# Fourier-layer convolution tower followed by an attention and gated-expert tail

A Trainium2 kernel in raw Bass, and a series of changes to it. Each change is traced through the code, then its result is given.

The tower takes 16 pairs of images through a pixel projection and four layers; each layer adds a truncated Fourier path (`rows_forward`, `columns_forward`, `mix`, `columns_back`) to a four-tap convolution and applies a leaky activation. The tensor engine writes all matmuls into eight PSUM banks, the scalar engine adds biases and makes the high parts of split float32 values, and the vector engine transposes, makes low parts and activates. GpSimd stores each pair's activations to DRAM, and the sync engine loads inputs, weights and halos. Each engine runs its own stream over the pairs with buffers alternating by `k`, and counting semaphores such as `s_acc`, `s_x`, `s_xt`, `s_fx`, `s_ft`, `s_fy` and `s_spec` order every hand-over. A second block then computes the attention and expert tail from the stored tower output.

## The inputs

The reference program's inputs, by name, type and shape:

~~~text
x: float32 [32, 64, 64, 3]
L0_tok_input_grid: float32 [64, 64, 2]
L0_tok_P_w: float32 [5, 32]
L0_tok_P_b: float32 [32]
L0_tok_spec_wr: float32 [4, 32, 32, 16, 16]
L0_tok_spec_wi: float32 [4, 32, 32, 16, 16]
L0_tok_conv_w: float32 [4, 32, 32, 3, 3]
L0_tok_conv_b: float32 [4, 32]
L0_tok_Q1_w: float32 [32, 32]
L0_tok_Q1_b: float32 [32]
L0_tok_Q2_w: float32 [32, 1]
L0_tok_Q2_b: float32 [1]
L0_attn_W: float32 [64, 64]
L0_ffn_hl_w: float32 [4, 16, 64]
L0_ffn_hl_b: float32 [4, 16]
L0_ffn_wq: float32 [4, 4, 16, 16]
L0_ffn_wk: float32 [4, 16, 16]
L0_ffn_wv: float32 [4, 16, 16]
L0_ffn_gate_w: float32 [4, 4, 64]
L0_ffn_gate_b: float32 [4, 4]
L0_ffn_ln_g: float32 [16]
L0_ffn_ln_b: float32 [16]
L0_ffn_fc1_w: float32 [16, 16]
L0_ffn_fc1_b: float32 [16]
L0_ffn_fc2_w: float32 [16, 16]
L0_ffn_fc2_b: float32 [16]
L0_ffn_fnorm_g: float32 [16]
L0_ffn_fnorm_b: float32 [16]
L0_ffn_fgate_w: float32 [4, 64]
~~~

## The kernel

This version passes the check below. Parts that the changes do not touch are left out, as marked.

~~~python
from contextlib import ExitStack
import numpy as np
import concourse.bass as bass
from concourse import mybir
F32 = mybir.dt.float32
F32R = mybir.dt.float32r
ALU = mybir.AluOpType
ACT = mybir.ActivationFunctionType
AX = mybir.AxisListType
ds = bass.ds
B, H, W = 32, 64, 64
C = 32
NL = 4
MODES = 16
G = 32
PITCH = G + 1
ROW = 2 * PITCH
AREA = PITCH * ROW
PAIRS = B // 2
HALF = G * G // 2
XIN = 20
def dft_constants():
# ... lines 23 to 26 left out
    ix = np.zeros((4, 2, 2, 4, 2, 2, 2, 2, G))
    k, g = np.arange(MODES), np.arange(G)
    for s in range(2):
        a = th * np.outer(2 * g + s, k)
# ... lines 31 to 60 left out
def build(nc, xin_d, pw_d, pb_d, dft_d, spec_d, conv_d, convb_d, q1w_d, q1b_d, q2w_d, q2b_d, tail_d, onehot_d, causal_d, out_d):
    x_d = nc.dram_tensor("activations", [PAIRS, 128, G * ROW], F32, kind="Internal").ap()
    h_d = nc.dram_tensor("tower_out", [PAIRS, 4, 2 * G * G], F32, kind="Internal").ap()
    build_tower(nc, xin_d, pw_d, pb_d, dft_d, spec_d, conv_d, convb_d, q1w_d, q1b_d, q2w_d, q2b_d, x_d, h_d)
    build_tail(nc, h_d, tail_d, onehot_d, causal_d, out_d)
def build_tower(nc, xin_d, pw_d, pb_d, dft_d, spec_d, conv_d, convb_d, q1w_d, q1b_d, q2w_d, q2b_d, x_d, h_d):
    with ExitStack() as ctx:
        def sb(name, shape, dt=F32):
            return ctx.enter_context(nc.sbuf_tensor(name, shape, dt))
        def sem(name):
            return ctx.enter_context(nc.semaphore(name))
        dft = sb("dft", [128, 960])
        ex = dft[:, 0:64]
        ey = dft[:, 64:192].rearrange("p (a n) -> p a n", a=2)
        iy = dft[:, 192:704].rearrange("p (m n) -> p m n", m=4)
        ix = dft[:, 704:960].rearrange("p (s n) -> p s n", s=2)
        pw = sb("pw", [128, 128])
        pb = sb("pb", [128, 1])
        q1w = sb("q1w", [128, 128])
# ... lines 80 to 87 left out
        shared = sb("shared", [128, 4 * B * C])
        xin = shared[:].rearrange("p (k m n) -> p k m n", k=2, m=2)
        x_now = sb("x_now", [128, 2, 2 * G, PITCH])
        halo = sb("halo", [128, AREA])
        halo_hi = sb("halo_hi", [128, 2, AREA], F32R)
        halo_lo = sb("halo_lo", [128, 2, AREA], F32R)
        xin_part = [halo_hi[:, k, 0:2 * G * G].rearrange("p (m n) -> p m n", m=2) for k in range(2)]
        pw_part = sb("pw_part", [128, 128], F32R)
        xt = sb("xt", [128, 2 * G, C])
        ft = sb("ft", [128, 2 * MODES, C])
        spec = sb("spec", [128, 4, 2 * MODES, 4, B])
        wspec = sb("wspec", [128, 4 * MODES, 3, C])
        zt = shared[:].rearrange("p (k b o) -> p k b o", k=4, b=B)
        vt = sb("vt", [128, 2, 16, 2, C])
        biased = sb("biased", [128, 2, HALF])
        hbiased = ft[:].rearrange("p a c -> p (a c)").rearrange("p (u n) -> p u n", u=2)
        hid = xt[:].rearrange("p i c -> p (i c)").rearrange("p (u n) -> p u n", u=4)
        h_now = sb("h_now", [128, 2, HALF])
        psum = ctx.enter_context(nc.psum_tensor("psum", [128, 8, HALF], F32))
        acc = [psum[:, 0, :], psum[:, 1, :]]
        vp = psum[:, 2:4, :].rearrange("p a b -> p (a b)")
        fxp = psum[:, 4:6, :]
        ap_ = psum[:, 6, 0:256]
        yp = psum[:, 7, :]
        zp = psum[:, :, :].rearrange("p a b -> p (a b)")
        s_const = sem("s_const")
        s_const2 = sem("s_const2")
        s_zero = sem("s_zero")
        s_past = sem("s_past")
        s_zhalo = sem("s_zhalo")
        s_zxin = sem("s_zxin")
        s_zspec = [sem("s_zspec0"), sem("s_zspec1")]
        s_xin = [sem("s_xin0"), sem("s_xin1")]
        s_pw = sem("s_pw")
        s_xhi = sem("s_xhi")
        s_xlo = sem("s_xlo")
        s_acc = sem("s_acc")
        s_bias = sem("s_bias")
        s_x = sem("s_x")
        s_store = [sem("s_store0"), sem("s_store1")]
        s_raw = sem("s_raw")
        s_hi = sem("s_hi")
        s_lo = sem("s_lo")
        s_xt = sem("s_xt")
        s_fx = sem("s_fx")
        s_ft = sem("s_ft")
        s_fy = sem("s_fy")
# ... lines 135 to 151 left out
        parts = [slice(0, AREA // 2), slice(AREA // 2, AREA)]
        def reached(eng, which, n):
            if not (isinstance(n, int) and n <= 0):
                eng.wait_ge(which, n)
        def over_pairs(eng, pair, after=None):
            pair(0, 0, True)
            pair(1, 1, False)
            with eng.Fori(1, PAIRS // 2) as it:
                pair(it * 2, 0, False)
                pair(it * 2 + 1, 1, False)
        def over_layers(eng, layer):
            with eng.Fori(0, NL - 1) as l:
                layer(l, False)
            layer(NL - 1, True)
        @block.sync
        def _(sp):
            for dst, src in ((pw[:], pw_d), (pb[:], pb_d), (dft[:], dft_d)):
                sp.dma_start(dst, src).then_inc(s_const, 16)
            sp.wait_ge(s_zxin, 2)
            def load_pair(p, k):
                for g in range(4):
                    sp.dma_start(xin[32 * g:32 * g + XIN, k], xin_d[:, ds(p * 2, 2), :]).then_inc(s_xin[k], 16)
            load_pair(0, 0)
            load_pair(1, 1)
            for dst, src in ((q1w[:], q1w_d), (q1b[:], q1b_d), (q2w[:], q2w_d), (q2b[:], q2b_d),
                             (conv_bias[:], convb_d)):
                sp.dma_start(dst, src).then_inc(s_const2, 16)
            sp.dma_start(wspec[:, :, 1:3, :], spec_d[0]).then_inc(s_w, 16)
            sp.dma_start(conv_stage[:], conv_d[0]).then_inc(s_cw, 16)
            with sp.Fori(1, PAIRS // 2) as it:
                for k in range(2):
                    sp.wait_ge(s_xhi, it * 2 + (k - 1))
                    sp.wait_ge(s_xlo, it * 2 + (k - 1))
                    load_pair(it * 2 + k, k)
            def load_halo(p):
                for s in range(2):
                    for r in range(2):
                        n = G * ROW - (s and r)
                        off = r * ROW + s
                        d = (1 - s) * 64 + (1 - r) * 32
                        g = s * 64 + r * 32
                        sp.dma_start(halo[d:d + 32, off:off + n],
                                     x_d[ds(p, 1), g:g + 32, 0:n].rearrange("a p n -> (a p) n")
                                     ).then_inc(s_raw, 16)
            def layer(l, last):
                for k in range(2):
                    sp.wait_ge(s_store[k], (l + 1) * (16 * PAIRS // 2))
                sp.sem_inc(s_past, 1)
                sp.wait_ge(s_acc, (l + 1) * (4 * PAIRS))
                sp.wait_ge(s_zhalo, 1)
                load_halo(0)
                if not last:
                    sp.wait_ge(s_mix, l + 1)
                    sp.dma_start(wspec[:, :, 1:3, :],
                                 spec_d[ds(l + 1, 1)].rearrange("a p n t o -> (a p) n t o")).then_inc(s_w, 16)
                    sp.wait_ge(s_cwlo, l + 1)
                    sp.wait_ge(s_cwhi, l + 1)
                    sp.dma_start(conv_stage[:],
                                 conv_d[ds(l + 1, 1)].rearrange("a p s n -> (a p) s n")).then_inc(s_cw, 16)
                with sp.Fori(1, PAIRS) as p:
                    sp.wait_ge(s_hi, l * B + p * 2)
                    sp.wait_ge(s_lo, l * B + p * 2)
                    load_halo(p)
            over_layers(sp, layer)
        @block.gpsimd
        def _(pool):
            nc.gpsimd.memset(xin[:, 0], 0.0).then_inc(s_zxin, 1)
            nc.gpsimd.memset(x_now[:, :, :, G:PITCH], 0.0).then_inc(s_zero, 1)
            nc.gpsimd.memset(halo[:], 0.0).then_inc(s_zhalo, 1)
            def store_pair(T, p, k):
                pool.wait_ge(s_x, T * 4 + 4)
                pool.dma_start(x_d[ds(p, 1)].rearrange("a p n -> (a p) n"),
                               x_now[:, k].rearrange("p i j -> p (i j)")).then_inc(s_store[k], 16)
            def negate(l):
                pool.wait_ge(s_w, (l + 1) * 16)
                pool.sem_inc(s_past, 1)
                nc.gpsimd.tensor_scalar(wspec[:, :, 0, :], wspec[:, :, 2, :], -1.0, None,
                                        ALU.mult).then_inc(s_neg, 1)
            def input_lo(p, k):
                pool.wait_ge(s_xhi, p + 1)
                reached(pool, s_xlo, p)
                nc.gpsimd.tensor_tensor(xin_part[k][64:128], xin[64:128, k], xin_part[k][64:128].bitcast(F32),
                                        ALU.subtract).then_inc(s_xlo, 1)
            pool.wait_ge(s_zhalo, 1)
            pool.wait_ge(s_zero, 1)
            input_lo(0, 0)
            input_lo(1, 1)
            pool.wait_ge(s_xlo, 2)
            nc.gpsimd.memset(spec[:, :, 0:MODES], 0.0).then_inc(s_zspec[0], 1)
            pool.wait_ge(s_zspec[0], 1)
            store_pair(0, 0, 0)
            with pool.Fori(1, PAIRS // 2) as it:
                for k in range(2):
                    input_lo(it * 2 + k, k)
                    store_pair(it * 2 + (k - 1), it * 2 + (k - 1), 1 - k)
            store_pair(PAIRS - 1, PAIRS - 1, 1)
            negate(0)
            with pool.Fori(0, NL - 1) as l:
                negate(l + 1)
                with pool.Fori(0, PAIRS // 2) as it:
                    for k in range(2):
                        store_pair(l * PAIRS + (it * 2 + (k + PAIRS)), it * 2 + k, k)
            with pool.Fori(0, PAIRS // 2) as it:
                for k in range(2):
                    pool.wait_ge(s_h, it * 2 + k + 1)
                    for u in range(4):
                        pool.dma_start(h_d[ds(it * 2 + k, 1), :, HALF * u:HALF * u + HALF]
                                       .rearrange("a p n -> (a p) n"),
                                       h_now[32 * u:32 * u + 4, k, :]).then_inc(s_hst[k], 16)
            for k in range(2):
                pool.wait_ge(s_hst[k], PAIRS // 2 * 4 * 16)
                pool.wait_ge(s_store[k], NL * PAIRS // 2 * 16)
        @block.tensor
        def _(pe):
            mm = nc.tensor.matmul
            def rows_forward(T):
                pe.wait_ge(s_xt, T * 2 + 2)
                reached(pe, s_ft, T)
                for m in range(2):
                    for h in range(2):
                        z = mm(fxp[64 * m:64 * m + 64, h, :], ex, xt[:, 32 * h + m:32 * h + 32:2, :],
                               start=True, stop=True)
                z.then_inc(s_fx, 1)
            def columns_forward(T):
                pe.wait_ge(s_ft, T + 1)
                reached(pe, s_spec, T)
                for kyb in range(4):
                    for ri in range(2):
                        for h in range(2):
                            k0 = ri * MODES + 4 * kyb + 2 * h
                            z = mm(ap_[64 * h:64 * h + 64, 64 * kyb:64 * kyb + 64],
                                   ft[:, k0:k0 + 2, :].rearrange("p a c -> p (a c)"), ey[:, ri, :],
                                   start=(ri == 0), stop=(ri == 1))
                z.then_inc(s_fy, 1)
            def project(T, k, first):
                pe.wait_ge(s_xlo, T + 1)
                for u in range(4):
                    if not (first and u < 2):
                        pe.wait_ge(s_x, T * 4 + (u - 1))
                    mm(acc[u % 2], pw_part[:], xin_part[k][:, :, 256 * u:256 * u + 256].rearrange("p m (i j) -> p i m j", j=G),
                       start=True, stop=True).then_inc(s_acc, 1)
                    if u == 1 and not first:
                        rows_forward(T - 1)
                if not first:
                    columns_forward(T - 1)
            pe.wait_ge(s_const, 16 * 3)
            pe.wait_ge(s_pw, 2)
            over_pairs(pe, project)
            rows_forward(PAIRS - 1)
            columns_forward(PAIRS - 1)
            pe.wait_ge(s_const2, 16 * 5)
            def mix(l):
                pe.wait_ge(s_spec, (l + 1) * PAIRS)
                pe.wait_ge(s_neg, l + 1)
                pe.wait_ge(s_x, (l + 1) * (4 * PAIRS))
                pe.sem_inc(s_past, 1)
                for kx in range(MODES):
                    for im in range(2):
                        col = (2 * kx + im) * 128
                        for ri in range(2):
                            for kyb in range(4):
                                z = mm(zp[32 * kyb:32 * kyb + 32, col:col + 128],
                                       wspec[:, kyb * MODES + kx, 1 + im - ri, :],
                                       spec[:, kyb, 2 * kx + ri].rearrange("p q b -> p (q b)"),
                                       start=(ri == 0), stop=(ri == 1))
                z.then_inc(s_mix, 1)
            def columns_back(l, p):
                for m in range(4):
                    z = mm(vp[:, 256 * m:256 * m + 256], iy[:, m, :],
                           zt[:, :, ds(p * 2, 2), :].rearrange("p k b o -> p k (b o)"), start=True, stop=True)
                z.then_inc(s_v, 1)
            def conv_units(l, p, k, units):
                T = l * PAIRS + p
                for u in units:
                    pe.wait_ge(s_x, T * 4 + (4 * PAIRS + u - 1))
                    if u == 0:
                        pe.wait_ge(s_hi, T * 2 + 2)
                        pe.wait_ge(s_lo, T * 2 + 2)
                    first = True
                    for wts, img in ((conv_hi, halo_hi), (conv_lo, halo_hi), (conv_hi, halo_lo)):
                        grid = img[:, k].rearrange("p (i j) -> p i j", j=PITCH)
                        for t in range(4):
                            di, dj = t // 2, t % 2
                            mm(acc[u % 2], wts[:, t, :], grid[:, 16 * u + 2 * di:16 * u + 2 * di + 16, dj:dj + G],
                               start=first, stop=False, skip_group_check=True)
                            first = False
                    if u == 0:
                        pe.wait_ge(s_vt, T + 1)
                    for ih in range(4):
                        for s in range(2):
                            z = mm(acc[u % 2][64 * s:64 * s + 64, 128 * ih:128 * ih + 128],
                                   vt[:, k, 4 * u + ih].rearrange("p r o -> p (r o)"), ix[:, s, :],
                                   start=False, stop=True, skip_group_check=True)
                    z.then_inc(s_acc, 1)
            def head_hidden(p, k):
                for u in range(4):
                    pe.wait_ge(s_x, p * 4 + (NL * PAIRS * 4 + u + 1))
                    if u >= 2:
                        pe.wait_ge(s_hid, p * 4 + (u - 1))
                    mm(fxp[:, u % 2, :], q1w[:], x_now[:, k, 16 * u:16 * u + 16, 0:G],
                       start=True, stop=True).then_inc(s_h1, 1)
            def head_out(p):
                pe.wait_ge(s_hid, p * 4 + 4)
                reached(pe, s_h, p)
                for u in range(4):
                    z = mm(yp[32 * u:32 * u + 4, :], q2w[:], hid[:, u, :], start=True, stop=True)
                z.then_inc(s_y, 1)
            def layer(l, last):
# ... lines 360 to 362 left out
                pe.wait_ge(s_cwlo, l + 1)
                def pair(p, k, first):
                    columns_back(l, p)
                    conv_units(l, p, k, (0, 1))
                    if last and not first:
                        head_hidden(p - 1, 1 - k)
                    elif not first:
                        rows_forward(l * PAIRS + p + (PAIRS - 1))
                    conv_units(l, p, k, (2, 3))
                    if last and not first:
                        head_out(p - 1)
                    elif not first:
                        columns_forward(l * PAIRS + p + (PAIRS - 1))
                over_pairs(pe, pair)
                if last:
                    head_hidden(PAIRS - 1, 1)
                    head_out(PAIRS - 1)
                else:
                    rows_forward(l * PAIRS + (2 * PAIRS - 1))
                    columns_forward(l * PAIRS + (2 * PAIRS - 1))
            over_layers(pe, layer)
        @block.scalar
        def _(act):
            copy = nc.scalar.activation
            def spectrum(T, b):
                act.wait_ge(s_fy, T + 1)
                for q in range(4):
                    g = slice(32 * q, 32 * q + 32)
                    z = copy(spec[g, :, :, q, ds(b, 2)],
                             ap_[g, :].rearrange("p (k b f) -> p k f b", k=4, b=2), ACT.Identity)
                z.then_inc(s_spec, 1)
            def input_hi(p, k, after):
                act.wait_ge(s_xin[k], (p + (2 - k)) * 32)
                if after:
                    act.wait_ge(s_acc, p * 4 - 4)
                copy(xin_part[k], xin[:, k], ACT.Identity).then_inc(s_xhi, 1)
            def project(T, k, first, more=True):
                for u in range(4):
                    act.wait_ge(s_acc, T * 4 + u + 1)
                    if u == 0 and not (isinstance(T, int) and T < 2):
                        act.wait_ge(s_store[k], (T - k) * 8)
                        act.wait_ge(s_xt, T * 2 - 2)
                    copy(x_now[:, k, 16 * u:16 * u + 16, 0:G],
                         acc[u % 2].rearrange("p (i j) -> p i j", j=G), ACT.Identity,
                         bias=pb[:]).then_inc(s_x, 1)
                if more:
                    input_hi(T + 2, k, True)
                if not first:
                    spectrum(T - 1, T * 2 - 2)
            act.wait_ge(s_const, 16 * 3)
            copy(pw_part[:], pw[:], ACT.Identity).then_inc(s_pw, 1)
            act.wait_ge(s_zxin, 2)
            input_hi(0, 0, False)
            input_hi(1, 1, False)
            act.wait_ge(s_zero, 1)
            project(0, 0, True)
            for z in s_zspec:
                act.wait_ge(z, 1)
            project(1, 1, False)
            with act.Fori(1, PAIRS // 2 - 1) as it:
                project(it * 2, 0, False)
                project(it * 2 + 1, 1, False)
            project(PAIRS - 2, 0, False, more=False)
            project(PAIRS - 1, 1, False, more=False)
            spectrum(PAIRS - 1, B - 2)
            act.wait_ge(s_const2, 16 * 5)
            def split_hi(T, k, m):
                act.wait_ge(s_raw, (T + 1) * 64)
                act.wait_ge(s_acc, T * 4 + (4 * PAIRS - 4))
                copy(halo_hi[:, k, parts[m]], halo[:, parts[m]], ACT.Identity).then_inc(s_hi, 1)
            def add_bias(T, u):
                act.wait_ge(s_acc, T * 4 + (4 * PAIRS + u + 1))
                copy(biased[:, u % 2, :], acc[u % 2], ACT.Identity, bias=bias_now[:]).then_inc(s_bias, 1)
            def head_bias(p, u):
                act.wait_ge(s_h1, p * 4 + u + 1)
                copy(hbiased[:, u % 2, :], fxp[:, u % 2, :], ACT.Identity, bias=q1b[:]).then_inc(s_h1b, 1)
            def head_read(p, k, early):
                act.wait_ge(s_y, p + 1)
                if not early:
                    act.wait_ge(s_hst[k], (p - k) * 32)
                for u in range(4):
                    z = copy(h_now[32 * u:32 * u + 4, k, :], yp[32 * u:32 * u + 4, :], ACT.Identity,
                             bias=q2b[32 * u:32 * u + 4, :])
                z.then_inc(s_h, 1)
            def layer(l, last):
# ... lines 448 to 453 left out
                def pair(p, k, first, more=True):
                    T = l * PAIRS + p
                    add_bias(T, 0)
                    add_bias(T, 1)
                    if last and not first:
                        for u in range(4):
                            head_bias(p - 1, u)
                    if more:
                        split_hi(T + 1, 1 - k, 0)
                    add_bias(T, 2)
                    add_bias(T, 3)
                    if more:
                        split_hi(T + 1, 1 - k, 1)
                    if last and not first:
                        head_read(p - 1, 1 - k, isinstance(p, int) and p < 3)
                    elif not first:
                        spectrum(T + (PAIRS - 1), p * 2 - 2)
                pair(0, 0, True)
                pair(1, 1, False)
                with act.Fori(1, PAIRS // 2 - 1) as it:
                    pair(it * 2, 0, False)
                    pair(it * 2 + 1, 1, False)
                pair(PAIRS - 2, 0, False)
                pair(PAIRS - 1, 1, False, more=False)
                if last:
                    for u in range(4):
                        head_bias(PAIRS - 1, u)
                    head_read(PAIRS - 1, 1, False)
                else:
                    spectrum(l * PAIRS + (2 * PAIRS - 1), B - 2)
            over_layers(act, layer)
        @block.vector
        def _(dve):
            vec = nc.vector
            vec.memset(xin[:, 1], 0.0).then_inc(s_zxin, 1)
            def turn_x(T, k, h):
                dve.wait_ge(s_x, T * 4 + 2 * h + 2)
                reached(dve, s_fx, T)
                vec.transpose(xt[:, 32 * h:32 * h + 32, :],
                              x_now[:, k, 32 * h:32 * h + 32, 0:G]).then_inc(s_xt, 1)
            def turn_rows(T):
                dve.wait_ge(s_fx, T + 1)
                reached(dve, s_fy, T)
                vec.transpose(ft[:].rearrange("p k c -> p c k"),
                              fxp.rearrange("p a b -> p (a b)").rearrange("p (i c) -> p c i", c=C)
                              ).then_inc(s_ft, 1)
            def project(T, k, first):
                turn_x(T, k, 0)
                if not first:
                    turn_rows(T - 1)
                turn_x(T, k, 1)
            dve.wait_ge(s_const, 16 * 3)
            dve.wait_ge(s_pw, 1)
            for g in (32, 96):
                z = vec.tensor_tensor(pw_part[g:g + 32, :], pw[g:g + 32, :], pw_part[g:g + 32, :].bitcast(F32),
                                      ALU.subtract)
            z.then_inc(s_pw, 1)
            project(0, 0, True)
            vec.memset(spec[:, :, MODES:2 * MODES], 0.0).then_inc(s_zspec[1], 1)
            project(1, 1, False)
            with dve.Fori(1, PAIRS // 2) as it:
                project(it * 2, 0, False)
                project(it * 2 + 1, 1, False)
            turn_rows(PAIRS - 1)
            def split_lo(T, k, m):
                dve.wait_ge(s_hi, T * 2 + m + 1)
                dve.wait_ge(s_acc, T * 4 + (4 * PAIRS - 4))
                vec.tensor_tensor(halo_lo[:, k, parts[m]], halo[:, parts[m]], halo_hi[:, k, parts[m]].bitcast(F32),
                                  ALU.subtract).then_inc(s_lo, 1)
            def leaky(out, src, **kw):
                return vec.scalar_tensor_tensor(out=out, in0=src, scalar=0.01, in1=src, op0=ALU.mult, op1=ALU.max)
            def activate(T, l, last, p, k, u):
                dve.wait_ge(s_bias, T * 4 + u + 1)
                if u == 0:
                    early = isinstance(p, int) and p < 2
                    if not last or early:
                        dve.wait_ge(s_store[k], (T + (PAIRS - k)) * 8)
                    else:
                        dve.wait_ge(s_h1, p * 4 - 4)
                leaky(x_now[:, k, 16 * u:16 * u + 16, 0:G],
                      biased[:, u % 2, :].rearrange("p (i j) -> p i j", j=G)).then_inc(s_x, 1)
            def head_activate(p, u):
                dve.wait_ge(s_h1b, p * 4 + u + 1)
                reached(dve, s_y, p)
                leaky(hid[:, u, :], hbiased[:, u % 2, :]).then_inc(s_hid, 1)
            dve.wait_ge(s_const2, 16 * 5)
            def layer(l, last):
                dve.wait_ge(s_cwhi, l + 1)
                vec.tensor_copy(bias_now[:], conv_bias[:, ds(l, 1)])
                vec.tensor_tensor(conv_lo[:], conv_stage[:], conv_hi[:].bitcast(F32),
                                  ALU.subtract).then_inc(s_cwlo, 1)
                split_lo(l * PAIRS, 0, 0)
                split_lo(l * PAIRS, 0, 1)
# ... lines 547 to 550 left out
                def pair(p, k, first, more=True):
                    T = l * PAIRS + p
                    dve.wait_ge(s_v, T + 1)
                    dve.wait_ge(s_acc, T * 4 + (4 * PAIRS - 4))
                    vec.transpose(vt[:, k].rearrange("p h r o -> p (h r) o").rearrange("p y o -> p o y"),
                                  vp.rearrange("p (f o) -> p o f", o=C)).then_inc(s_vt, 1)
                    activate(T, l, last, p, k, 0)
                    activate(T, l, last, p, k, 1)
                    if not last:
                        turn_x(T + PAIRS, k, 0)
                        if not first:
                            turn_rows(T + (PAIRS - 1))
                    elif not first:
                        for u in range(4):
                            head_activate(p - 1, u)
                    if more:
                        split_lo(T + 1, 1 - k, 0)
                    activate(T, l, last, p, k, 2)
                    activate(T, l, last, p, k, 3)
                    if more:
                        split_lo(T + 1, 1 - k, 1)
                    if not last:
                        turn_x(T + PAIRS, k, 1)
                pair(0, 0, True)
                pair(1, 1, False)
                with dve.Fori(1, PAIRS // 2 - 1) as it:
                    pair(it * 2, 0, False)
                    pair(it * 2 + 1, 1, False)
                pair(PAIRS - 2, 0, False)
                pair(PAIRS - 1, 1, False, more=False)
                if last:
                    for u in range(4):
                        head_activate(PAIRS - 1, u)
                else:
                    turn_rows(l * PAIRS + (2 * PAIRS - 1))
            over_layers(dve, layer)
NH, NE, D = 4, 4, 16
TOKENS = B * H // 128 * W
NEG = -1e30
TAIL = [("ident", 128), ("w_attn", 128), ("hl", 128), ("hl_b", 1), ("wq", 256), ("wk", 64), ("wvi", 128),
        ("kmask", 4), ("vmask", 4), ("gate", 32), ("gate_b", 16), ("fc1", 128), ("fc1_b", D), ("fc2", 128),
        ("fc2_b", D), ("ln_g", D), ("ln_b", D), ("fnorm_g", D), ("fnorm_b", D), ("fgate", 8), ("fold", 64)]
def build_tail(nc, h_d, tail_d, onehot_d, causal_d, out_d):
    with ExitStack() as ctx:
        def sb(name, shape, dt=F32):
            return ctx.enter_context(nc.sbuf_tensor(name, shape, dt))
        def sem(name):
            return ctx.enter_context(nc.semaphore(name))
# ... lines 599 to 628 left out
        psum = ctx.enter_context(nc.psum_tensor("t_psum", [128, 8, 512], F32))
# ... lines 630 to 669 left out
        s_stored = sem("t_stored")
        def reached(eng, which, n):
            if n > 0:
                eng.wait_ge(which, n)
        block = ctx.enter_context(nc.Block())
        CHUNK = 8
        @block.sync
        def _(sp):
            for b2 in range(2):
                for s in range(2):
                    for r in range(2):
                        rows = slice(64 * b2 + r, 64 * b2 + 64, 2)
                        sp.dma_start(h_in[rows, :, s, :],
                                     h_d[:, 2 * s + r, :].rearrange("b (i m j) -> i b m j", m=2, j=G)[:, :, b2, :]
                                     ).then_inc(s_load, 16)
            sp.dma_start(consts[:], tail_d).then_inc(s_const, 16)
            sp.dma_start(lq[64:128].rearrange("p b e s -> p b (e s)"), onehot_d).then_inc(s_const, 16)
            sp.dma_start(kr[64:128].rearrange("p b n t -> p b (n t)"), causal_d).then_inc(s_const, 16)
            sp.wait_ge(s_out, 1)
            for b2 in range(2):
                sp.dma_start(out_d[b2:B:2].rearrange("b y x -> y b x"),
                             h1[64 * b2:64 * b2 + 64]).then_inc(s_stored, 16)
            sp.wait_ge(s_stored, 32)
        @block.gpsimd
        def _(pool):
            nc.gpsimd.memset(ebd[:], 0.0).then_inc(s_zero, 1)
        @block.tensor
        def _(pe):
            mm = nc.tensor.matmul
            def turn(src, n, free=None):
                pe.wait_ge(s_norm, n)
                if free:
                    pe.wait_ge(*free)
                for k in range(8):
                    t = nc.tensor.transpose(bank(0, 2)[:, 128 * k:128 * k + 128],
                                            src[:, 2 * k:2 * k + 2, :].rearrange("p a b -> p (a b)"), ident)
                t.then_inc(s_turn, 1)
                pe.wait_ge(s_turned, n)
# ... lines 708 to 729 left out
            for k in range(4):
                mm(bank(2 + k)[0:64, :], c["hl"][:, 64 * (k // 2):64 * (k // 2) + 64],
                   zT[:, 4 * (k % 2):4 * (k % 2) + 4, :], start=True, stop=True).then_inc(s_mm, 1)
            pe.wait_ge(s_mc, 4)
            toks = lambda k: sxT[:, CHUNK * k:CHUNK * k + CHUNK, :]
            for k in range(4):
                for e in range(NE):
# ... lines 737 to 739 left out
                    mm(bank((6 + e) % 8)[0:64, :], c["wq"][0:64, 64 * e:64 * e + 64], toks(k),
                       start=True, stop=True).then_inc(s_mm, 1)
                mm(bank(2 + k)[0:64, :], c["wk"][0:64, :], toks(k), start=True, stop=True).then_inc(s_mm, 1)
            pe.wait_ge(s_vc, 4)
            for k in range(8):
# ... lines 745 to 810 left out
            def root(n, m):
                act.wait_ge(s_var, n)
                copy(small[:, 3, 0:m], small[:, 2, 0:m], ACT.Sqrt).then_inc(s_std, 1)
            def turned(n):
                act.wait_ge(s_turn, n)
                copy(zT[:].rearrange("p a b -> p (a b)"), bank(0, 2), ACT.Identity).then_inc(s_turned, 1)
# ... lines 817 to 870 left out
        def _(dve):
            vec = nc.vector
            chain = [0]
            def link(ins):
                chain[0] += 1
                ins.then_inc(s_dve, 1)
                dve.wait_ge(s_dve, chain[0])
            def wide(a, n):
                return a.unsqueeze(2).to_broadcast([128, a.shape[1], n])
            def normalise(src, out, n, m, eps, count, last=True):
                total, mean, var, root, inv = (small[:, k, 0:m] for k in range(5))
                cen = xc[:].rearrange("p a b -> p (a b)").rearrange("p (m n) -> p m n", n=n)
# ... lines 883 to 895 left out
            def link_free(ins):
                link(ins)
# ... lines 898 to 935 left out
            for i in range(B + 2):
                if i < B:
# ... lines 938 to 942 left out
                    vec.tensor_tensor(dif[:, i % 2, :].rearrange("p (a t) -> p a t", t=H), s4,
                                      wide(small[:, i % 2, 0:8], H), ALU.subtract).then_inc(s_df, 1)
                if i >= 2:
                    j = i - 2
# ... lines 947 to 970 left out
            link(vec.tensor_reduce(gm, g3, AX.X, ALU.max))
            vec.tensor_tensor(g3, g3, wide(gm, NE), ALU.subtract).then_inc(s_gd, 1)
            dve.wait_ge(s_ge, 1)
            link(vec.tensor_reduce(gm, g3, AX.X, ALU.add))
# ... lines 975 to 1017 left out
            link(vec.tensor_reduce(fm, lg, AX.X, ALU.max))
            vec.tensor_tensor(fl, lg, wide(fm, NH), ALU.subtract).then_inc(s_fe, 1)
            dve.wait_ge(s_fee, 1)
            link(vec.tensor_reduce(fm, fl, AX.X, ALU.add))
# ... lines 1022 to 1025 left out
def tail_inputs(t):
    t = {k: np.asarray(v) for k, v in t.items()}
    def diag(w, n, rows=128):
        a, b = w.shape
        out = np.zeros((rows, n * b), np.float32)
        for k in range(n):
            out[a * k:a * k + a, b * k:b * k + b] = w
        return out
    def heads(ws, rows=128):
        a, b = ws[0].shape
        out = np.zeros((rows, len(ws) * b), np.float32)
        for k, w in enumerate(ws):
            out[a * k:a * k + a, b * k:b * k + b] = w
        return out
# ... lines 1040 to 1065 left out
    row = lambda a: np.tile(a.reshape(1, -1), (128, 1))
# ... lines 1067 to 1072 left out
    p["fold"] = np.tile(np.eye(64, dtype=np.float32), (2, 1))
    onehot = np.tile(np.eye(64, dtype=np.float32)[:, None, :], (1, B, NE)).reshape(64, B, NE * H)
    causal = np.where(np.tri(H, dtype=bool), 0.0, NEG).astype(np.float32)
    causal = np.tile(causal[:, None, :], (1, B, NH)).reshape(64, B, NH * H)
    return {"tail": np.concatenate([p[n] for n, _ in TAIL], axis=1), "onehot": onehot, "causal": causal}
def tower_inputs(t):
# ... lines 1079 to 1083 left out
    def per_pixel(w, rows=128):
        n, m = w.shape
        out = np.zeros((rows, 4 * m), np.float32)
        for g in range(4):
            out[n * g:n * g + n, m * g:m * g + m] = w
        return out
# ... lines 1090 to 1102 left out
    four = lambda b: np.tile(np.asarray(b).reshape(-1), 4).reshape(128, 1)
    return {
        "xin": xin.reshape(XIN, B, G * G),
        "pw": np.tile(per_pixel(np.asarray(t["L0_tok_P_w"]), 32), (4, 1)),
# ... lines 1107 to 1110 left out
        "convb": np.ascontiguousarray(np.tile(np.asarray(t["L0_tok_conv_b"]), (1, 4)).T),
# ... lines 1112 to 1114 left out
        "q2b": np.tile(np.asarray(t["L0_tok_Q2_b"]).reshape(-1), 128).reshape(128, 1),
    }
def kernel(**inputs):
# ... lines 1118 to 1122 left out
    for name, a in laid.items():
        arrays[f"in_{name}"] = np.ascontiguousarray(a)
        args.append(nc.dram_tensor(f"in_{name}", a.shape, mybir.dt.from_np(a.dtype), kind="ExternalInput").ap())
    args.append(nc.dram_tensor("out", (B, H, W), F32, kind="ExternalOutput").ap())
# ... lines 1127 to 1130 left out
~~~

## The check

Each version is built for the chip and then run in the instruction-level simulator with its race detector on. The run must end, and the outputs must be finite and agree with the reference within bounds. A version can fail by a data race (a PSUM bank conflict among them), a semaphore race, a deadlock, NaN or inf, wrong values, a read of memory that it has not written, or a refusal by the build. The simulator fills memory that was never written with NaN and refuses most reads of bytes that still belong to an earlier tile.

## Change 1, to the kernel above

~~~diff
--- before.py
+++ after.py
@@ -99,6 +99,7 @@
         wspec = sb("wspec", [128, 4 * MODES, 3, C])
         zt = shared[:].rearrange("p (k b o) -> p k b o", k=4, b=B)
         vt = sb("vt", [128, 2, 16, 2, C])
+        xt_odd = vt[:].rearrange("p k h r o -> p (k h r o)").rearrange("p (i c) -> p i c", c=C)
         biased = sb("biased", [128, 2, HALF])
         hbiased = ft[:].rearrange("p a c -> p (a c)").rearrange("p (u n) -> p u n", u=2)
         hid = xt[:].rearrange("p i c -> p (i c)").rearrange("p (u n) -> p u n", u=4)
@@ -264,11 +265,11 @@
         @block.tensor
         def _(pe):
             mm = nc.tensor.matmul
-            def rows_forward(T):
+            def rows_forward(T, xt=xt):
                 pe.wait_ge(s_xt, T * 2 + 2)
                 reached(pe, s_ft, T)
-                for m in range(2):
-                    for h in range(2):
+                for h in range(2):
+                    for m in range(2):
                         z = mm(fxp[64 * m:64 * m + 64, h, :], ex, xt[:, 32 * h + m:32 * h + 32:2, :],
                                start=True, stop=True)
                 z.then_inc(s_fx, 1)
@@ -290,14 +291,15 @@
                         pe.wait_ge(s_x, T * 4 + (u - 1))
                     mm(acc[u % 2], pw_part[:], xin_part[k][:, :, 256 * u:256 * u + 256].rearrange("p m (i j) -> p i m j", j=G),
                        start=True, stop=True).then_inc(s_acc, 1)
-                    if u == 1 and not first:
-                        rows_forward(T - 1)
+                    if u == 1 and not (isinstance(T, int) and T < 2):
+                        columns_forward(T - 2)
                 if not first:
-                    columns_forward(T - 1)
+                    rows_forward(T - 1, (xt_odd, xt)[k])
             pe.wait_ge(s_const, 16 * 3)
             pe.wait_ge(s_pw, 2)
             over_pairs(pe, project)
-            rows_forward(PAIRS - 1)
+            columns_forward(PAIRS - 2)
+            rows_forward(PAIRS - 1, xt_odd)
             columns_forward(PAIRS - 1)
             pe.wait_ge(s_const2, 16 * 5)
             def mix(l):
@@ -306,14 +308,14 @@
                 pe.wait_ge(s_x, (l + 1) * (4 * PAIRS))
                 pe.sem_inc(s_past, 1)
                 for kx in range(MODES):
-                    for im in range(2):
-                        col = (2 * kx + im) * 128
-                        for ri in range(2):
+                    for ri in range(2):
+                        for im in range(2):
+                            col = (2 * kx + im) * 128
                             for kyb in range(4):
                                 z = mm(zp[32 * kyb:32 * kyb + 32, col:col + 128],
                                        wspec[:, kyb * MODES + kx, 1 + im - ri, :],
                                        spec[:, kyb, 2 * kx + ri].rearrange("p q b -> p (q b)"),
-                                       start=(ri == 0), stop=(ri == 1))
+                                       start=(ri == 0), stop=(ri == 1), skip_group_check=True)
                 z.then_inc(s_mix, 1)
             def columns_back(l, p):
                 for m in range(4):
@@ -405,10 +407,10 @@
                     copy(x_now[:, k, 16 * u:16 * u + 16, 0:G],
                          acc[u % 2].rearrange("p (i j) -> p i j", j=G), ACT.Identity,
                          bias=pb[:]).then_inc(s_x, 1)
+                if not isinstance(T, int):
+                    spectrum(T - 2, T * 2 - 4)
                 if more:
                     input_hi(T + 2, k, True)
-                if not first:
-                    spectrum(T - 1, T * 2 - 2)
             act.wait_ge(s_const, 16 * 3)
             copy(pw_part[:], pw[:], ACT.Identity).then_inc(s_pw, 1)
             act.wait_ge(s_zxin, 2)
@@ -422,8 +424,10 @@
             with act.Fori(1, PAIRS // 2 - 1) as it:
                 project(it * 2, 0, False)
                 project(it * 2 + 1, 1, False)
-            project(PAIRS - 2, 0, False, more=False)
-            project(PAIRS - 1, 1, False, more=False)
+            for T in (PAIRS - 2, PAIRS - 1):
+                project(T, T % 2, False, more=False)
+                spectrum(T - 2, T * 2 - 4)
+            spectrum(PAIRS - 2, B - 4)
             spectrum(PAIRS - 1, B - 2)
             act.wait_ge(s_const2, 16 * 5)
             def split_hi(T, k, m):
@@ -486,9 +490,9 @@
         def _(dve):
             vec = nc.vector
             vec.memset(xin[:, 1], 0.0).then_inc(s_zxin, 1)
-            def turn_x(T, k, h):
+            def turn_x(T, k, h, xt=xt, ring=1):
                 dve.wait_ge(s_x, T * 4 + 2 * h + 2)
-                reached(dve, s_fx, T)
+                reached(dve, s_fx, T - (ring - 1))
                 vec.transpose(xt[:, 32 * h:32 * h + 32, :],
                               x_now[:, k, 32 * h:32 * h + 32, 0:G]).then_inc(s_xt, 1)
             def turn_rows(T):
@@ -498,10 +502,10 @@
                               fxp.rearrange("p a b -> p (a b)").rearrange("p (i c) -> p c i", c=C)
                               ).then_inc(s_ft, 1)
             def project(T, k, first):
-                turn_x(T, k, 0)
-                if not first:
-                    turn_rows(T - 1)
-                turn_x(T, k, 1)
+                if not (isinstance(T, int) and T < 2):
+                    turn_rows(T - 2)
+                turn_x(T, k, 0, (xt, xt_odd)[k], 2)
+                turn_x(T, k, 1, (xt, xt_odd)[k], 2)
             dve.wait_ge(s_const, 16 * 3)
             dve.wait_ge(s_pw, 1)
             for g in (32, 96):
@@ -514,6 +518,7 @@
             with dve.Fori(1, PAIRS // 2) as it:
                 project(it * 2, 0, False)
                 project(it * 2 + 1, 1, False)
+            turn_rows(PAIRS - 2)
             turn_rows(PAIRS - 1)
             def split_lo(T, k, m):
                 dve.wait_ge(s_hi, T * 2 + m + 1)
~~~

The change runs the projection's row and column transforms later, alternating `xt` with `xt_odd` over `vt`, and makes `im` the inner loop of `ri` in `mix`. Two things are to be checked: whether each `zp` group in `mix` keeps its first product until its `ri == 1` matmul adds to it, and whether `s_fx` orders every `turn_x` write after the last read of that buffer.

`col = (2 * kx + im) * 128`, and a bank holds 512 columns, so both `im` columns of one `kx` share a bank: 0 and 128 for `kx` 0. In each quadrant `kyb` the order is now start at 0, start at 128, then the `ri == 1` matmuls at 0 and 128. The Trainium skill's PSUM page states that a start matmul clears the written bits of its whole bank on the quadrants it writes, and that a later matmul without start overwrites where the bit is clear. The second start therefore clears column block 0, and its `ri == 1` matmul replaces the first product; only `im` 1 is a sum. `skip_group_check=True` waives the group check for these matmuls, and by the same rule a chip computes the same values.

For `xt` and `xt_odd`, `turn_x` with `ring` 2 waits `s_fx >= T - 1`, the increment of `rows_forward(T - 2)`, the last reader of the same parity. Layer calls with `ring` 1 wait for `rows_forward(T - 1)`. These writes are ordered. The `im` 0 half of every mode leaves `mix` without its `ri` 0 product, so the outputs are wrong.

Verdict: it gives wrong values.

Result: the version gave wrong values.

~~~text
output 0 (32, 64, 64): relative error 2.486e-01 (under 2e-2 is asked for); farthest at (3, 26, 34): -0.8092939853668213 for -1.6876165866851807
~~~

## Change 2, to the kernel above

~~~diff
--- before.py
+++ after.py
@@ -411,7 +411,7 @@
                     spectrum(T - 1, T * 2 - 2)
             act.wait_ge(s_const, 16 * 3)
             copy(pw_part[:], pw[:], ACT.Identity).then_inc(s_pw, 1)
-            act.wait_ge(s_zxin, 2)
+            act.wait_ge(s_zxin, 1)
             input_hi(0, 0, False)
             input_hi(1, 1, False)
             act.wait_ge(s_zero, 1)
~~~

The change lowers the scalar engine's wait on `s_zxin`, ahead of its first two `input_hi` calls, from 2 to 1. Two things are to be checked: whether the `s_xin[k]` wait in `input_hi` orders both memsets of `xin` before its reads, and whether a wait for 1 on `s_zxin`, which gpsimd and vector each increment once, is free of a semaphore race.

`load_pair` stands behind `sp.wait_ge(s_zxin, 2)` on the sync engine, so its DMAs are issued only after both memsets have finished. Each call issues four DMAs of 16, or 64 on `s_xin[k]`. `input_hi(0, 0, False)` waits for (0 + 2) * 32 = 64 on `s_xin[0]`, and `input_hi(1, 1, False)` for (1 + 1) * 32 = 64 on `s_xin[1]`. Each read of `xin` thus follows its loads and both memsets; a chip would read the right bytes.

`s_zxin` receives one increment from `nc.gpsimd.memset(xin[:, 0], 0.0).then_inc(s_zxin, 1)` and one from `vec.memset(xin[:, 1], 0.0).then_inc(s_zxin, 1)`. Each is the first instruction of its engine's stream, with no wait ahead of it, so nothing orders the two. Either can raise the count to 1, and `act.wait_ge(s_zxin, 1)` passes after whichever finishes first. The value 1 does not say which memset is done, whereas 2 requires both. A wait that increments of two unordered engines can each meet is a semaphore race, which the check rejects although no data here depends on it.

Verdict: it fails with a semaphore race.

Result: the version failed with a semaphore race.

~~~text
SemaphoreRace: Activation (I-2228) waits for semaphore $105 s_zxin >= 1, which can be met by Pool (I-222) (incremented it to 1) and also by DVE (I-3007) (incremented it to 2): on hardware the wait may pass after either.
~~~

## Change 3, to the kernel above

~~~diff
--- before.py
+++ after.py
@@ -99,6 +99,7 @@
         wspec = sb("wspec", [128, 4 * MODES, 3, C])
         zt = shared[:].rearrange("p (k b o) -> p k b o", k=4, b=B)
         vt = sb("vt", [128, 2, 16, 2, C])
+        xt_odd = vt[:].rearrange("p k h r o -> p (k h r o)").rearrange("p (i c) -> p i c", c=C)
         biased = sb("biased", [128, 2, HALF])
         hbiased = ft[:].rearrange("p a c -> p (a c)").rearrange("p (u n) -> p u n", u=2)
         hid = xt[:].rearrange("p i c -> p (i c)").rearrange("p (u n) -> p u n", u=4)
@@ -264,11 +265,14 @@
         @block.tensor
         def _(pe):
             mm = nc.tensor.matmul
-            def rows_forward(T):
+            def stay_busy(n):
+                for _ in range(n):
+                    mm(yp[:, 0:128], dft[:, 0:128], dft[:, 0:128], start=True, stop=True)
+            def rows_forward(T, xt=xt):
                 pe.wait_ge(s_xt, T * 2 + 2)
                 reached(pe, s_ft, T)
-                for m in range(2):
-                    for h in range(2):
+                for h in range(2):
+                    for m in range(2):
                         z = mm(fxp[64 * m:64 * m + 64, h, :], ex, xt[:, 32 * h + m:32 * h + 32:2, :],
                                start=True, stop=True)
                 z.then_inc(s_fx, 1)
@@ -290,15 +294,20 @@
                         pe.wait_ge(s_x, T * 4 + (u - 1))
                     mm(acc[u % 2], pw_part[:], xin_part[k][:, :, 256 * u:256 * u + 256].rearrange("p m (i j) -> p i m j", j=G),
                        start=True, stop=True).then_inc(s_acc, 1)
-                    if u == 1 and not first:
-                        rows_forward(T - 1)
+                    if u == 1 and not (isinstance(T, int) and T < 2):
+                        columns_forward(T - 2)
                 if not first:
-                    columns_forward(T - 1)
+                    rows_forward(T - 1, (xt_odd, xt)[k])
+                    stay_busy(4)
             pe.wait_ge(s_const, 16 * 3)
             pe.wait_ge(s_pw, 2)
             over_pairs(pe, project)
-            rows_forward(PAIRS - 1)
+            columns_forward(PAIRS - 2)
+            stay_busy(6)
+            rows_forward(PAIRS - 1, xt_odd)
+            stay_busy(6)
             columns_forward(PAIRS - 1)
+            stay_busy(6)
             pe.wait_ge(s_const2, 16 * 5)
             def mix(l):
                 pe.wait_ge(s_spec, (l + 1) * PAIRS)
@@ -378,8 +387,11 @@
                     head_hidden(PAIRS - 1, 1)
                     head_out(PAIRS - 1)
                 else:
+                    stay_busy(6)
                     rows_forward(l * PAIRS + (2 * PAIRS - 1))
+                    stay_busy(6)
                     columns_forward(l * PAIRS + (2 * PAIRS - 1))
+                    stay_busy(6)
             over_layers(pe, layer)
         @block.scalar
         def _(act):
@@ -405,10 +417,10 @@
                     copy(x_now[:, k, 16 * u:16 * u + 16, 0:G],
                          acc[u % 2].rearrange("p (i j) -> p i j", j=G), ACT.Identity,
                          bias=pb[:]).then_inc(s_x, 1)
+                if not isinstance(T, int):
+                    spectrum(T - 2, T * 2 - 4)
                 if more:
                     input_hi(T + 2, k, True)
-                if not first:
-                    spectrum(T - 1, T * 2 - 2)
             act.wait_ge(s_const, 16 * 3)
             copy(pw_part[:], pw[:], ACT.Identity).then_inc(s_pw, 1)
             act.wait_ge(s_zxin, 2)
@@ -422,8 +434,10 @@
             with act.Fori(1, PAIRS // 2 - 1) as it:
                 project(it * 2, 0, False)
                 project(it * 2 + 1, 1, False)
-            project(PAIRS - 2, 0, False, more=False)
-            project(PAIRS - 1, 1, False, more=False)
+            for T in (PAIRS - 2, PAIRS - 1):
+                project(T, T % 2, False, more=False)
+                spectrum(T - 2, T * 2 - 4)
+            spectrum(PAIRS - 2, B - 4)
             spectrum(PAIRS - 1, B - 2)
             act.wait_ge(s_const2, 16 * 5)
             def split_hi(T, k, m):
@@ -486,9 +500,9 @@
         def _(dve):
             vec = nc.vector
             vec.memset(xin[:, 1], 0.0).then_inc(s_zxin, 1)
-            def turn_x(T, k, h):
+            def turn_x(T, k, h, xt=xt, ring=1):
                 dve.wait_ge(s_x, T * 4 + 2 * h + 2)
-                reached(dve, s_fx, T)
+                reached(dve, s_fx, T - (ring - 1))
                 vec.transpose(xt[:, 32 * h:32 * h + 32, :],
                               x_now[:, k, 32 * h:32 * h + 32, 0:G]).then_inc(s_xt, 1)
             def turn_rows(T):
@@ -498,10 +512,10 @@
                               fxp.rearrange("p a b -> p (a b)").rearrange("p (i c) -> p c i", c=C)
                               ).then_inc(s_ft, 1)
             def project(T, k, first):
-                turn_x(T, k, 0)
-                if not first:
-                    turn_rows(T - 1)
-                turn_x(T, k, 1)
+                if not (isinstance(T, int) and T < 2):
+                    turn_rows(T - 2)
+                turn_x(T, k, 0, (xt, xt_odd)[k], 2)
+                turn_x(T, k, 1, (xt, xt_odd)[k], 2)
             dve.wait_ge(s_const, 16 * 3)
             dve.wait_ge(s_pw, 1)
             for g in (32, 96):
@@ -514,6 +528,7 @@
             with dve.Fori(1, PAIRS // 2) as it:
                 project(it * 2, 0, False)
                 project(it * 2 + 1, 1, False)
+            turn_rows(PAIRS - 2)
             turn_rows(PAIRS - 1)
             def split_lo(T, k, m):
                 dve.wait_ge(s_hi, T * 2 + m + 1)
~~~

The change runs the projection's row and column transforms later, alternating `xt` with `xt_odd` laid over `vt`, and adds `stay_busy` matmuls into `yp`. Two things are to be checked: whether `s_fx` orders every `turn_x` write after `rows_forward` has read that buffer, and whether each `stay_busy` call writes bank 7 when no engine reads it and no result there is still needed.

The vector engine's `project` sends pair `T` to `(xt, xt_odd)[k]`, so a buffer comes back every second pair. `turn_x` with `ring` 2 waits `s_fx >= T - 1`, the increment that `rows_forward(T - 2)` posts after reading that buffer. `(xt_odd, xt)[k]` gives `rows_forward(T - 1)` the opposite parity. Layer calls use `ring` 1 and wait for every earlier row transform. The first `vt` write follows `turn_rows(15)`, which waited `s_fx >= 16`, past the last `xt_odd` read. The buffers are ordered.

`stay_busy` opens and closes its group in `yp`, bank 7. The printed reader of `yp` is `head_read`, used in the last layer only; `zp`, which also spans bank 7, is written by `mix`, which follows the projection's calls. Layer calls sit in the `else` branch, after 16 pairs: `conv_units` at `u` 3 has waited `s_x >= T * 4 + 66`, an `activate` of that layer behind an `add_bias`. Scalar and vector queues are strict FIFO by the Trainium skill's PSUM page, so anything they took from `zp` ahead of their `pair` calls is finished. Then `mix` rewrites bank 7 with `start=True`, on the same engine and in order.

Verdict: it passes the check.

Result: the version passed the check.

## Change 4, on top of change 3

~~~diff
--- before.py
+++ after.py
@@ -265,9 +265,6 @@
         @block.tensor
         def _(pe):
             mm = nc.tensor.matmul
-            def stay_busy(n):
-                for _ in range(n):
-                    mm(yp[:, 0:128], dft[:, 0:128], dft[:, 0:128], start=True, stop=True)
             def rows_forward(T, xt=xt):
                 pe.wait_ge(s_xt, T * 2 + 2)
                 reached(pe, s_ft, T)
@@ -298,16 +295,12 @@
                         columns_forward(T - 2)
                 if not first:
                     rows_forward(T - 1, (xt_odd, xt)[k])
-                    stay_busy(4)
             pe.wait_ge(s_const, 16 * 3)
             pe.wait_ge(s_pw, 2)
             over_pairs(pe, project)
             columns_forward(PAIRS - 2)
-            stay_busy(6)
             rows_forward(PAIRS - 1, xt_odd)
-            stay_busy(6)
             columns_forward(PAIRS - 1)
-            stay_busy(6)
             pe.wait_ge(s_const2, 16 * 5)
             def mix(l):
                 pe.wait_ge(s_spec, (l + 1) * PAIRS)
@@ -322,7 +315,7 @@
                                 z = mm(zp[32 * kyb:32 * kyb + 32, col:col + 128],
                                        wspec[:, kyb * MODES + kx, 1 + im - ri, :],
                                        spec[:, kyb, 2 * kx + ri].rearrange("p q b -> p (q b)"),
-                                       start=(ri == 0), stop=(ri == 1))
+                                       start=(ri == 0), stop=(ri == 1), skip_group_check=True)
                 z.then_inc(s_mix, 1)
             def columns_back(l, p):
                 for m in range(4):
@@ -387,11 +380,8 @@
                     head_hidden(PAIRS - 1, 1)
                     head_out(PAIRS - 1)
                 else:
-                    stay_busy(6)
                     rows_forward(l * PAIRS + (2 * PAIRS - 1))
-                    stay_busy(6)
                     columns_forward(l * PAIRS + (2 * PAIRS - 1))
-                    stay_busy(6)
             over_layers(pe, layer)
         @block.scalar
         def _(act):
~~~

The change removes `stay_busy` with all its calls and passes `skip_group_check=True` to the matmuls of `mix`. Two things are to be checked: whether each `zp` group in `mix` is complete before another `start=True` reaches its bank and quadrant, and whether the waits in `rows_forward` and `columns_forward` order `fxp`, `ft` and `ap_` without the removed matmuls between them.

`mix` keeps the order `kx`, `im`, `ri`, `kyb`. For one `col` it issues four `start=True` matmuls, one in each range `32 * kyb:32 * kyb + 32`, and then four `stop=True` matmuls to the same ranges. Only after these does `im` or `kx` move `col` by 128. A start clears written bits over its bank and quadrant, and matmuls complete in program order, so each two-product sum is finished before the next start reaches its quadrant. `skip_group_check=True` hides no broken group here.

`rows_forward(T)` waits `s_xt >= 2T + 2`, both halves of its input, and `s_ft >= T`, which `turn_rows(T - 1)` posts after reading `fxp`. `columns_forward(T)` waits `s_ft >= T + 1`, so `ft` is filled, and `s_spec >= T`, so `spectrum(T - 1)` has read `ap_`. `turn_rows(T)` itself waits `s_fx >= T + 1` and `s_fy >= T`, protecting `ft` from the earlier `columns_forward`.

The removed matmuls read `dft`, wrote `yp[:, 0:128]` and incremented no semaphore. None of these waits counted on them, and no printed line uses their product.

Verdict: it passes the check.

Result: the version passed the check.

## Change 5, to the kernel above

~~~diff
--- before.py
+++ after.py
@@ -284,11 +284,11 @@
                                    start=(ri == 0), stop=(ri == 1))
                 z.then_inc(s_fy, 1)
             def project(T, k, first):
-                pe.wait_ge(s_xlo, T + 1)
+                pe.wait_ge(s_xin[k], (T + (2 - k)) * 16)
                 for u in range(4):
                     if not (first and u < 2):
                         pe.wait_ge(s_x, T * 4 + (u - 1))
-                    mm(acc[u % 2], pw_part[:], xin_part[k][:, :, 256 * u:256 * u + 256].rearrange("p m (i j) -> p i m j", j=G),
+                    mm(acc[u % 2], pw[:], xin[:, k, :, 256 * u:256 * u + 256].rearrange("p m (i j) -> p i m j", j=G),
                        start=True, stop=True).then_inc(s_acc, 1)
                     if u == 1 and not first:
                         rows_forward(T - 1)
~~~

The change makes `project` multiply `pw` by `xin` directly in place of `pw_part` and `xin_part`, waiting on `s_xin[k]` instead of `s_xlo`. Two things are to be checked: whether the 128-partition contraction of `pw` with `xin` counts each input product once, and whether the waits hold each read of `xin[:, k]` after all four of its loads and before `load_pair` overwrites it.

`tower_inputs` tiles the projection weights four times down `pw`, and `load_pair` puts the same 20 input rows at partitions 0, 32, 64 and 96. `pw_part` and `xin_part` hold high or low parts in those groups, so their 128-partition contraction adds up to one product. `pw` with `xin` holds the full value in each group, so every product is counted four times. That fault would show only in the final values.

`load_pair` issues four DMAs, each adding 16 to `s_xin[k]`, so one pair is worth 64. The new wait asks for (T + (2 - k)) * 16: 32 for pair 0 on `s_xin[0]`. All four DMAs are in flight, and completions on the DMA engines are not ordered by issue, so any of them can contribute to those 32. The wait does not say which of the four row groups has landed, and the matmul reads all four. This semaphore race is met at PE's first pair, long before any output is compared.

Later waits fall short too: pair 2 asks for 64, which pair 0 alone supplies. `load_pair` still waits on `s_xhi` and `s_xlo`, neither of which covers PE's new reads of `xin`.

Verdict: it fails with a semaphore race.

Result: the version failed with a semaphore race.

~~~text
SemaphoreRace: PE (I-402) waits for semaphore $108 s_xin0 >= 32, which can be met by SP (I-56) (incremented it to 16), SP (I-57) (incremented it to 32) and also by SP (I-58) (incremented it to 48), SP (I-59) (incremented it to 64): on hardware the wait may pass after either.
~~~
